# A change to a kernel

A Trainium2 kernel in raw Bass. Each change is traced through the code before it is run; then its result is given, and at the end why.

## The inputs

From the reference program:

~~~python
kernel_name = 'mk_flamingo_gated_d2_seqx_r4_99f862'
~~~

The reference program's inputs, by name, type and shape:

~~~text
x: float32 [4, 512, 512]
ctx_2048: float32 [4, 512, 512]
g_xattn: float32 [2]
g_ffn: float32 [2]
L0_ffn_w_gate: float32 [512, 8]
L0_ffn_wi_0: float32 [8, 512, 256]
L0_ffn_wi_1: float32 [8, 512, 256]
L0_ffn_wo: float32 [8, 256, 512]
L1_xattn_decay: float32 []
L1_xattn_W_in: float32 [512, 512]
L1_xattn_b_in: float32 [512]
L1_xattn_W_out: float32 [512, 512]
L1_xattn_b_out: float32 [512]
L1_xattn_gamma: float32 [512]
L1_xattn_beta: float32 [512]
L1_ffn_Wr: float32 [512, 64]
L1_ffn_router_bias: float32 [64]
L1_ffn_Wg: float32 [64, 512, 128]
L1_ffn_Wu: float32 [64, 512, 128]
L1_ffn_Wd: float32 [64, 128, 512]
L1_ffn_Sg: float32 [2, 512, 512]
L1_ffn_Su: float32 [2, 512, 512]
L1_ffn_Sd: float32 [2, 512, 512]
~~~

## The kernel

This version passes the check below. Parts that the changes do not touch are left out, as marked.

~~~python
from contextlib import ExitStack
import concourse.bass as bass
from concourse import mybir
F32 = mybir.dt.float32
F32R = mybir.dt.float32r
BF16 = mybir.dt.bfloat16
I32 = mybir.dt.int32
U32 = mybir.dt.uint32
ALU = mybir.AluOpType
ACT = mybir.ActivationFunctionType
AX = mybir.AxisListType
P = 128
B, SEQ, D = 4, 512, 512
# ... lines 14 to 16 left out
HEAD = 64
# ... lines 18 to 34 left out
def need(eng, sem, value, alone=0):
    if not isinstance(value, int):
        if alone:
            eng.wait_ge(sem, alone)
        eng.wait_ge(sem, value)
    elif value > 0:
        eng.wait_ge(sem, value)
def row(t, k):
    if isinstance(k, int):
        return t[:, k, :]
    return t[:, bass.ds(k, 1), :].rearrange("p o d -> p (o d)")
def valid(*tiles, n=TILES):
    return all(not isinstance(k, int) or 0 <= k < n for k in tiles)
def steps(eng, step, n, ring, lead, tail):
    first, last = max(-(-lead // ring), -(-4 // ring)), (n - lead) // ring
# ... lines 50 to 56 left out
def build(nc, A, out):
    ctx = ExitStack()
    with ctx:
        def sb(name, shape, dt=F32, c=ctx, side=None):
            return c.enter_context(nc.sbuf_tensor(name, shape, dt, side=side))
        bank = [ctx.enter_context(nc.psum_tensor(f"bank{n}", [P, 512], F32)) for n in range(8)]
# ... lines 63 to 66 left out
        before = sb("before", [P, P], BF16)
# ... lines 68 to 135 left out
def attention(nc, A, T):
    c = ExitStack()
    with c:
        def sb(name, shape, dt=F32):
            return c.enter_context(nc.sbuf_tensor(name, shape, dt))
        def sem(name):
            return c.enter_context(nc.semaphore(name))
        x_sb, bank = T["x_sb"], T["bank"]
        ident, identb, onesb, before = T["ident"], T["identb"], T["onesb"], T["before"]
        gates, iota_e, base0, rowid = T["gates"], T["iota_e"], T["base0"], T["rowid"]
        w01, wo0, s_w0, s_zero1 = T["w01"], T["wo0"], T["s_w0"], T["s_zero1"]
        zeros, chosen = T["zeros"], T["chosen"]
        kd = T["wout"][:].rearrange("p (s h) d -> p s h d", s=2)
        xn = sb("xn", [P, 2, D])
        q = sb("q", [P, D])
        vT = sb("vT", [P, 2, 4, 3, HEAD])
        negmax = sb("negmax", [P, 2, 8], BF16)
        probs = T["win"][:].rearrange("p (s h) d -> p s h d", s=2)
        attn = sb("attn", [P, D])
        numer = sb("numer", [P, D])
        xnT = sb("xnT", [P, DB, P])
        bn = sb("bn", [P, 2, 6])
        mv = sb("mv", [P, 2, 2])
        rstd = sb("rstd", [P, 2])
        ve, power = sb("ve", [P, 2]), sb("power0", [P, 2])
        ln1 = sb("ln1", [P, 2, 2])
        ln2 = sb("ln2", [P, 2, 2])
        logits = sb("logits", [P, E0])
        m8 = sb("m8", [P, 8])
        i8 = sb("i8", [P, 8], U32)
        idxf = sb("idxf", [P, 2])
        onehot = sb("onehot", [P, 2, E0])
        mask = sb("mask", [P, 2, E0], BF16)
        rows = sb("rows", [P, E0])
        junk = sb("junk", [P, 2, E0])
        slotf = sb("slotf", [P, 2])
        wg = sb("wg", [P, DB, E0])
        graw = sb("graw", [P, 4])
        ccol, ucol, ones = T["ccol"], T["ucol"], T["ones"]
        flip = xnT[:, 0, :]
        decay = sb("decay", [1, 4])
        kdec = sb("kdec", [1, 1])
        invt = sb("invt", [1, 1])
        crow = attn[0:1, :]
        wsel = sb("wsel", [P, B, TPB, B])
        urow = sb("urow", [B, D])
        padf, padrow = sb("padf", [P, E0]), sb("padrow", [P, E0], I32)
        cnt, ntf, nti = sb("cnt", [P, E0]), sb("ntf", [P, E0]), sb("nti", [P, E0], I32)
        cum = sb("cum", [1, E0])
        texp, tskip, trow = (sb(n, [1, L0_TILES]) for n in ("texp", "tskip", "trow"))
        csum = sb("csum", [P, 1])
        usum = sb("usum", [P, 4 * TILES])
        big = sb("big", [P, L0_TILES * E0])
        past = big[0:1, 0:L0_TILES * E0].rearrange("p (t e) -> p t e", e=E0)
        slots = usum[:, 2 * TILES:4 * TILES]
        iota_i = iota_e[0:1, 0:L0_TILES]
        bin_col, woutT = T["bin_col"], T["summary"]
        parts = ExitStack()
        k_hi, k_lo, q_parts = (parts.enter_context(nc.sbuf_tensor(n, [P, 2, 2, D], F32R)) for n in ("k_hi", "k_lo", "q_parts"))
        parts.close()
        ctx_late = sb("ctx_late", [P, TILES - 4, D])
        s_xA, s_xB, s_small = sem("xA_loaded"), sem("xB_loaded"), sem("small_loaded")
        kd_loaded = [sem("kd_loaded_even"), sem("kd_loaded_odd")]
        v_loaded = [sem("v_loaded_even"), sem("v_loaded_odd")]
        consts_ready, gates_ready = sem("consts_ready"), sem("gates_ready")
        pm_full, pm_read = sem("pm_full"), sem("pm_read")
        k_hi_ready, k_lo_ready, q_ready = sem("k_hi_ready"), sem("k_lo_ready"), sem("q_ready")
        q_hi_ready, q_split, recip_ready = sem("q_hi_ready"), sem("q_split"), sem("recip_ready")
        var_ready, ln2_ready, xn_ready = sem("var_ready"), sem("ln2_ready"), sem("xn_ready")
        ctx_loaded = [sem(f"ctx_loaded_{n}") for n in range(2)]
        ctx_summed, ln_done = sem("ctx_summed"), sem("ln_done")
        cnt_full, pad_ready, sum_full = sem("cnt_full"), sem("pad_ready"), sem("weights_sum_full")
        s_bias = sem("summary_bias_loaded")
        s_full, p_ready, p_used, qk_done = sem("s_full"), sem("p_ready"), sem("p_used"), sem("qk_done")
        sums_ready, po_read, x1_ready = sem("sums_ready"), sem("po_read"), sem("x1_ready")
        xnT_full, xnT_ready = sem("xnT_full"), sem("xnT_ready")
        lg_full, mask_ready, pos_full, pos_read = sem("lg_full"), sem("mask_ready"), sem("pos_full"), sem("pos_read")
        slot_ready = sem("slot_ready")
        scattered = T["scattered0"]
        pS, pO, pM, pT = bank[0:2], bank[2:6], bank[6], bank[7]
# ... lines 216 to 227 stand in the diff
            for h in range(2):
                for half_ in range(2):
                    eng.dma_start(kd[half_ * HEAD:half_ * HEAD + HEAD, slot, h, :], src[h]).then_inc(kd_loaded[slot], 16)
        def load_v(eng, t, slot):
            src = A["ctx_by_column"][t] if isinstance(t, int) else \
                A["ctx_by_column"][bass.ds(t, 1)].rearrange("o p h s c -> p (o h) s c")
            for h in range(2):
                eng.dma_start(vT[:, slot, :, 2 * h, :], src[:, h]).then_inc(v_loaded[slot], 16)
        def pad(eng, experts_):
            eng.wait_ge(pad_ready, 1)
            for e in experts_:
                first = eng.value_load(padrow[0:1, e:e + 1], min_val=0, max_val=TAB0_ROWS - P)
                eng.dma_start(T["tab0"][bass.ds(first, P), :], zeros[:, 0:D]).then_inc(T["s_padded"], 16)
        @block.sync
        def _(sp):
            sp.dma_start(x_sb[:, 0:NA, :], x_v[:, 0:NA, :]).then_inc(s_xA, 16)
            sp.dma_start(decay[0:1, 0:1], A["L1_xattn_decay"]).then_inc(s_small, 16)
            sp.dma_start(graw[:, 0:2], A["g_xattn"].partition_broadcast(P)).then_inc(s_small, 16)
            sp.dma_start(graw[:, 2:4], A["g_ffn"].partition_broadcast(P)).then_inc(s_small, 16)
            sp.dma_start(wg[:], A["L0_ffn_w_gate"].rearrange("(b p) e -> p b e", p=P)).then_inc(s_small, 16)
            for t in range(2):
                load_k(sp, t, t)
            sp.dma_start(x_sb[:, NA:, :], x_v[:, NA:, :]).then_inc(s_xB, 16)
            for t in range(2):
                load_v(sp, t, t)
            sp.wait_ge(consts_ready, 1)
            sp.dma_start(T["tab0"][DUMMY_ROW:, :].rearrange("(r p) d -> p r d", p=P),
                         zeros[:, 0:D].unsqueeze(1).broadcast_to([P, E0, D])).then_inc(s_zero1, 16)
            t1 = T["tab1"].rearrange("(n r p) d -> n p r d", p=P, n=ZERO_CHUNKS)
            sums = T["sums1"].rearrange("(n r p) d -> n p r d", p=P, n=E0)
            w01_v = w01[:].rearrange("p (e b) m -> p e b m", e=E0)
            wo0_v = wo0[:].rearrange("p (e b) d -> p e b d", e=E0)
            def pick(t, u):
                return t[u] if isinstance(u, int) else t[bass.ds(u, 1)].rearrange("o r d -> (o r) d")
            def behind(u):
                at = [w01_v[:, u, :, 0:M0], w01_v[:, u, :, M0:2 * M0], wo0_v[:, u]] if isinstance(u, int) else [
                    x.rearrange("p o b m -> p (o b) m") for x in (
                        w01_v[:, bass.ds(u, 1), :, 0:M0], w01_v[:, bass.ds(u, 1), :, M0:2 * M0], wo0_v[:, bass.ds(u, 1)])]
                for x, name in zip(at, ("L0_ffn_wi_0", "L0_ffn_wi_1", "L0_ffn_wo")):
                    sp.dma_start(x, pick(A[name], u).rearrange("(b p) m -> p b m", p=P)).then_inc(s_w0, 16)
                for n in range(2):
                    chunk = t1[u * 2 + n] if isinstance(u, int) else \
                        t1[bass.ds(u * 2 + n, 1)].rearrange("o p r d -> p (o r) d")
                    sp.dma_start(chunk, zeros[:].unsqueeze(1).broadcast_to(
                        [P, E1 * CAP1 // (ZERO_CHUNKS * P), XW])).then_inc(s_zero1, 16)
                chunk = sums[u] if isinstance(u, int) else sums[bass.ds(u, 1)].rearrange("o p r d -> p (o r) d")
                sp.dma_start(chunk, zeros[:, 0:D].unsqueeze(1).broadcast_to(
                    [P, B * SEQ // (E0 * P), D])).then_inc(s_zero1, 16)
            behind(0)
            with sp.Fori(1, TILES // 2) as u:
                for n in range(2):
                    t = u * 2 + n
                    sp.wait_ge(k_lo_ready, t - 1)
                    load_k(sp, t, n)
                    if n == 0:
                        behind(u)
                    sp.wait_ge(p_used, u * 16 + (n * 8 - 8))
                    load_v(sp, t, n)
            def load_context(n):
                for t in range(4 * n, 4 * n + 4):
                    sp.dma_start(ctx_at[t], c_v[:, t, :]).then_inc(ctx_loaded[min(n, 1)], 16)
            sp.dma_start(woutT[:], A["W_out_turned"].rearrange("(b p) d -> p b d", p=P)).then_inc(s_bias, 16)
            sp.dma_start(bin_col[:], A["L1_xattn_b_in"].rearrange("(b p) -> p b", p=P),
                         allow_slow_non_contiguous=True).then_inc(s_bias, 16)
            sp.wait_ge(k_lo_ready, TILES)
            load_context(0)
            sp.wait_ge(qk_done, TILES)
            for n in range(1, 4):
                load_context(n)
            sp.wait_ge(p_used, 8 * TILES)
            sp.dma_start(T["win"][:], A["W_in_turned"].rearrange("(b p) d -> p b d", p=P)).then_inc(T["s_win"], 16)
            pad(sp, range(0, 4))
        @block.gpsimd
        def _(pool):
            nc.gpsimd.memset(ident[:], 0.0)
            nc.gpsimd.memset(onesb[:], 1.0)
            nc.gpsimd.memset(zeros[:], 0.0)
            pool.drain()
            nc.gpsimd.iota(zeros[:, D:D + 1].bitcast(I32), [[0, 1]], base=NO_TOKEN, channel_multiplier=1)
            nc.gpsimd.memset(vT[:, :, :, 1, :], 1.0)
            nc.gpsimd.memset(chosen[:], 0.0)
            nc.gpsimd.memset(flip, 0.0)
            nc.gpsimd.memset(ones[:], 1.0)
            nc.gpsimd.memset(invt[:], 1.0 / SEQ)
            nc.gpsimd.memset(wsel[:], 0.0)
            nc.gpsimd.memset(power[:], -0.5)
            nc.gpsimd.iota(iota_e[:], [[1, E1]], base=0, channel_multiplier=0, allow_small_or_imprecise_dtypes=True)
            nc.gpsimd.iota(base0[:], [[E0_STRIDE, E0]], base=0, channel_multiplier=0,
                           allow_small_or_imprecise_dtypes=True)
            nc.gpsimd.iota(T["base1"][:], [[CAP1, E1]], base=0, channel_multiplier=0,
                           allow_small_or_imprecise_dtypes=True)
            nc.gpsimd.iota(rowid[:], [[0, 1]], base=0, channel_multiplier=1, allow_small_or_imprecise_dtypes=True)
            pool.drain()
            nc.gpsimd.affine_select(ident[:], ident[:], [[-1, P]], ALU.not_equal, 1.0, base=0, channel_multiplier=1)
            nc.gpsimd.affine_select(flip, flip, [[1, P]], ALU.not_equal, 1.0, base=1 - P, channel_multiplier=1)
            nc.gpsimd.affine_select(before[:], onesb[:], [[1, P]], ALU.is_ge, 0.0, base=-1, channel_multiplier=-1)
            pool.drain()
            nc.gpsimd.tensor_copy(identb[:], ident[:])
            pool.drain()
            nc.gpsimd.engine_nop().then_inc(consts_ready, 1)
            def low_half(k, h):
                s = k % 2
                pool.wait_ge(k_hi_ready, k + 1)
# ... lines 331 to 336 stand in the diff
                    for k in range(2):
                        nc.gpsimd.indirect_dma_start(
                            T["tab0"], bass.IndirectOffsetOnAxis(T["slot0"][:, i - 3, k:k + 1], 0),
                            xn[:, (i - 3) % 2, :], None).then_inc(scattered[(i - 3) % 2], 16)
                if i == TILES + 2:
                    pool.wait_ge(pad_ready, 1)
                    for e in range(6, E0):
                        nc.gpsimd.indirect_dma_start(T["tab0"], bass.IndirectOffsetOnAxis(padrow[:, e:e + 1], 0),
                                                     zeros[:, 0:D], None).then_inc(T["s_padded_too"], 16)
                if valid(i + 2):
                    s = i % 2
                    need(pool, q_split, i + 2)
                    nc.gpsimd.tensor_scalar(q[:], x_sb[:, i + 2, :], ln1[:, s, 0:1], ln1[:, s, 1:2],
                                            ALU.mult, ALU.add).then_inc(q_ready, 1)
                if valid(i + 1):
                    low_half(i + 1, 0)
                if valid(i - 1):
                    pool.wait_ge(po_read, i)
                    for n in range(2):
                        cols_ = slice(n * D // 2, (n + 1) * D // 2)
                        pool.wait_ge(recip_ready, 2 * i + n - 1)
                        nc.gpsimd.tensor_tensor(attn[:, cols_], attn[:, cols_], numer[:, cols_], ALU.mult)
                    pool.drain()
                    nc.gpsimd.tensor_tensor(x_sb[:, i - 1, :], x_sb[:, i - 1, :], attn[:],
# ... lines 361 to 366 stand in the diff
                    pool.wait_ge(var_ready, i + 4)
                    nc.gpsimd.tensor_tensor(rstd[:, a:z], ve[:, a:z], power[:, a:z], ALU.pow)
                    pool.drain()
                    for n, ln in ((0, ln2[:, (i - 1) % 2]), (1, ln1[:, (i + 3) % 2])):
                        if n in cols:
                            if n == 0:
                                need(pool, xn_ready, i - 2)
                            nc.gpsimd.tensor_copy(ln[:, 0:1], rstd[:, n:n + 1])
                            last = nc.gpsimd.tensor_scalar(ln[:, 1:2], mv[:, n, 0:1], rstd[:, n:n + 1], -1.0,
                                                           ALU.mult, ALU.mult)
                            if n == 0:
# ... lines 378 to 391 stand in the diff
            pe.wait_ge(s_small, SMALL)
            pe.wait_ge(crow_ready, 1)
            for j in range(TPB):
                last = nc.tensor.matmul(pM[:, j:j + 1], crow[0:1, j * P:j * P + P], ones[0:1, 0:1], start=True, stop=True)
            last.then_inc(col_full, 1)
            pe.wait_ge(col_ready, 1)
            nc.tensor.matmul(pM[:, 0:TPB], flip, ccol[:, 0, :], start=True, stop=True).then_inc(col_full, 1)
            pe.wait_ge(wsel_ready, 1)
            def weighted_context(tiles):
                for t in tiles:
                    if t in (0, 4):
                        pe.wait_ge(ctx_loaded[t // 4], 16 * (TILES - 4) if t else 64)
                    last = nc.tensor.matmul(pM[0:B, :], wsel[:, t // TPB, t % TPB, :], ctx_at[t],
                                            start=(t == 0), stop=(t == TILES - 1))
                if t == TILES - 1:
                    last.then_inc(ctx_summed, 1)
            def counts():
                nc.tensor.matmul(pS[0][:, 0:E0], onesb[:], mask[:, (TILES - 1) % 2, :], start=True, stop=False)
                nc.tensor.matmul(pS[0][:, 0:E0], onesb[:], chosen[:, (TILES - 1) % 2, :], start=False,
                                 stop=True).then_inc(cnt_full, 1)
            def weights_sum():
                for j in range(TPB):
                    last = nc.tensor.matmul(pS[1][:, 0:1], ccol[:, 1, j:j + 1].broadcast_to([P, P]), ones[:, 0:1],
                                            start=(j == 0), stop=(j == TPB - 1))
                last.then_inc(sum_full, 1)
            def context_columns():
                pe.wait_ge(urow_ready, 1)
                for n in range(DB):
                    last = nc.tensor.transpose(pM[:, n * B:n * B + B], urow[:, n * P:n * P + P], ident[0:B, 0:B])
                last.then_inc(uT_full, 1)
            def scores(i, s, sb_):
                for h in range(2):
                    need(pe, p_ready, i * 8 + (sb_ * 2 + h - 1))
                    for part in (k_hi, k_lo):
                        last = nc.tensor.matmul(pS[h][:], part[:, s, h, sb_ * P:sb_ * P + P], q_parts[:, s, h, :],
                                                start=(part is k_hi), stop=False)
                if sb_ == 3:
                    last.then_inc(qk_done, 1)
                if sb_ == 0:
                    need(pe, pm_read, i * 8 + 8)
                for h in range(2):
                    for t in range(4):
                        m = h * 4 + t
                        last = nc.tensor.matmul(pS[h][:, t * P:t * P + P],
                                                negmax[:, s, m:m + 1].broadcast_to([P, P]), identb[:],
                                                start=False, stop=(t == 3))
                    last.then_inc(s_full, 1)
            def values(k, s, sb_, h):
                need(pe, p_ready, k * 8 + (sb_ * 2 + h + 1))
                nc.tensor.matmul(pO[s * 2 + h][:], vT[:, s, sb_, h:h + 2, :].rearrange("p a c -> p (a c)"),
# ... lines 442 to 449 stand in the diff
                if valid(i):
                    need(pe, q_split, i + 1)
                    need(pe, k_lo_ready, i + 1)
                for b in range(4):
                    if valid(i):
                        scores(i, s, b)
                    if b > 0 and valid(i + 1):
                        rough(i + 1, o, (None, 1, 3, 5)[b])
                    if b == 1 and valid(i):
                        need(pe, po_read, i - 1)
                        pe.wait_ge(v_loaded[s], u * 32 + 32)
                    for h in range(2):
                        if b == 0 and valid(i - 1):
                            values(i - 1, o, 3, h)
                        if b > 0 and valid(i):
                            values(i, s, b - 1, h)
                        if b == 3 and h == 0 and valid(i + 1):
                            rough(i + 1, o, 6)
                    if b == 0 and valid(i - 3):
                        need(pe, mask_ready, i - 2)
                        nc.tensor.matmul(pT[:, 0:E0], before[:], mask[:, o, :], start=True, stop=False)
                        nc.tensor.matmul(pT[:, 0:E0], onesb[:], chosen[:, o, :], start=False,
                                         stop=True).then_inc(pos_full, 1)
                        if isinstance(i, int) and i == TILES + 1:
                            weights_sum()
                            weighted_context(range(6, 9))
                        if isinstance(i, int) and i == TILES + 2:
                            counts()
                    if valid(i + 1):
                        if b == 0:
                            need(pe, q_split, i + 2)
                            need(pe, k_hi_ready, i + 2)
                        rough(i + 1, o, (0, 2, 4, 7)[b])
                    if isinstance(i, int) and (i, b) == (TILES, 1):
                        weighted_context(range(0, 2))
                    if isinstance(i, int) and (i, b) == (TILES, 3):
                        weighted_context(range(2, 6))
                    if isinstance(i, int) and (i, b) == (TILES + 1, 1):
                        weighted_context(range(9, 10))
                    if isinstance(i, int) and (i, b) == (TILES + 1, 3):
                        weighted_context(range(10, 13))
                    if b == 0 and valid(i - 2):
                        need(pe, pos_read, i - 2)
                        need(pe, xn_ready, i - 1)
                        for t in range(DB):
                            last = nc.tensor.transpose(pT[:, t * P:t * P + P], xn[:, s, t * P:t * P + P], ident[:])
                        last.then_inc(xnT_full, 1)
                    if b == 2 and valid(i - 2):
                        need(pe, xnT_ready, i - 1)
                        for d in range(DB):
                            last = nc.tensor.matmul(pT[:, 0:E0], xnT[:, d, :], wg[:, d, :],
                                                    start=(d == 0), stop=(d == DB - 1))
                        last.then_inc(lg_full, 1)
            steps(pe, step, TILES, 2, 2, 3)
            weighted_context(range(13, TILES))
            context_columns()
        @block.scalar
        def _(act):
            act.wait_ge(s_small, SMALL)
            nc.scalar.activation(decay[0:1, 1:2], decay[0:1, 0:1], ACT.Exp, scale=-1.0)
            nc.scalar.activation(gates[:], graw[:], ACT.Tanh).then_inc(gates_ready, 1)
            def step(i, u, odd):
                s, o = odd, 1 - odd
                for b in range(4):
                    if valid(i):
                        for h in range(2):
                            n = b * 2 + h
                            need(act, p_used, i * 8 + (n - 3))
                            need(act, s_full, i * 8 + (n + 1))
                            nc.scalar.activation(probs[:, b % 2, h, :], pS[h][:], ACT.Exp,
                                                 scale=1.0 / HEAD).then_inc(p_ready, 1)
                    if b == 0 and valid(i - 1):
                        need(act, x1_ready, i - 1)
                        need(act, p_used, i * 8)
                        nc.scalar.copy(attn[0:HEAD, :], pO[o * 2][HEAD:P, :])
                        nc.scalar.copy(attn[HEAD:P, :], pO[o * 2 + 1][0:HEAD, :]).then_inc(sums_ready, 1)
                    if b == 1 and valid(i - 1):
                        for h in range(2):
                            hp = slice(HEAD * h, HEAD * h + HEAD)
                            last = nc.scalar.activation(numer[hp, :], pO[o * 2 + h][hp, :], ACT.Copy, scale=gates[hp, 0:1])
                        last.then_inc(po_read, 1)
                    if b == 0 and valid(i - 2):
                        need(act, xnT_full, i - 1)
                        nc.scalar.copy(xnT[:].rearrange("p d t -> p (d t)"), pT[:]).then_inc(xnT_ready, 1)
                    if b == 3 and valid(i + 2):
                        need(act, qk_done, i + 1)
                        need(act, q_ready, i + 3)
                        for h in range(2):
                            hp = slice(HEAD * h, HEAD * h + HEAD)
                            last = nc.scalar.copy(q_parts[hp, s, h, :], q[hp, :])
                        last.then_inc(q_hi_ready, 1)
                        need(act, kd_loaded[s], 64 * u + 128)
                        for h in range(2):
                            last = nc.scalar.copy(k_hi[:, s, h, :], kd[:, s, h, :])
                        last.then_inc(k_hi_ready, 1)
                    if b == 3 and valid(i - 1):
                        half_ = u + (odd - 1) // 2
                        need(act, ln2_ready, i, alone=1)
                        need(act, scattered[o], half_ * 32)
                        nc.scalar.activation(xn[:, o, :], row(x_sb, i - 1), ACT.Identity,
                                             scale=ln2[:, o, 0:1], bias=ln2[:, o, 1:2]).then_inc(xn_ready, 1)
            steps(act, step, TILES, 2, 2, 2)
            pad(act, range(4, 6))
            act.wait_ge(ctx_summed, 1)
            nc.scalar.copy(urow[:], pM[0:B, :]).then_inc(urow_ready, 1)
            act.wait_ge(uT_full, 1)
            nc.scalar.copy(ucol[:].rearrange("p n b -> p (n b)"), pM[:, 0:DB * B])
        @block.vector
        def _(dve):
            dve.wait_ge(consts_ready, 1)
            def state_weights():
                dve.wait_ge(gates_ready, 1)
                nc.vector.tensor_scalar(decay[0:1, 2:3], decay[0:1, 1:2], 1.0, None, ALU.add)
                dve.drain()
                nc.vector.reciprocal(kdec[:], decay[0:1, 2:3])
                dve.drain()
                nc.vector.tensor_tensor_scan(crow, kdec[:].broadcast_to([1, SEQ]), invt[:].broadcast_to([1, SEQ]),
                                             0.0, ALU.mult, ALU.add).then_inc(crow_ready, 1)
                dve.wait_ge(col_full, 1)
                nc.vector.tensor_copy(ccol[:, 0, :], pM[:, 0:TPB]).then_inc(col_ready, 1)
                dve.wait_ge(col_full, 2)
                for j in range(TPB):
                    nc.vector.tensor_copy(ccol[:, 1, j:j + 1], pM[:, TPB - 1 - j:TPB - j])
                dve.drain()
                for b in range(B):
                    last = nc.vector.tensor_copy(wsel[:, b, :, b], ccol[:, 1, :])
                last.then_inc(wsel_ready, 1)
            def rough_max(k, s, m):
# ... lines 578 to 584 stand in the diff
                nc.vector.tensor_copy(logits[:], pT[:, 0:E0])
                dve.drain()
                nc.vector.max(m8[:], logits[:])
            def choose(k, s):
                dve.drain()
                nc.vector.max_index(i8[:], m8[:], logits[:])
                nc.vector.tensor_copy(row(T["top0"], k), m8[:, 0:2])
                dve.drain()
                nc.vector.tensor_copy(idxf[:], i8[:, 0:2])
                dve.drain()
                for c_ in range(2):
                    nc.vector.tensor_scalar(onehot[:, c_, :], iota_e[:, 0:E0], idxf[:, c_:c_ + 1], None, ALU.is_equal)
                dve.drain()
                nc.vector.tensor_tensor(mask[:, s, :], onehot[:, 0, :], onehot[:, 1, :],
                                        ALU.add).then_inc(mask_ready, 1)
            def place(k, s):
                need(dve, pos_full, k + 1)
                nc.vector.tensor_tensor(rows[:], pT[:, 0:E0], base0[:], ALU.add).then_inc(pos_read, 1)
                nc.vector.tensor_tensor(chosen[:, 1 - s, :], chosen[:, s, :], mask[:, s, :], ALU.add)
                dve.drain()
                for c_ in range(2):
                    nc.vector.tensor_tensor_reduce(out=junk[:, c_, :], in0=onehot[:, c_, :], in1=rows[:], scale=1.0,
                                                   scalar=0.0, op0=ALU.mult, op1=ALU.add,
                                                   accum_out=slotf[:, c_:c_ + 1])
                dve.drain()
                nc.vector.tensor_copy(row(T["slot0"], k), slotf[:]).then_inc(slot_ready, 1)
            def step(i, u, odd):
                s, o = odd, 1 - odd
                if isinstance(i, int) and i == NA - 3:
                    dve.wait_ge(s_xB, 16)
                cols = [n for n, k in enumerate((i - 1, i + 3)) if valid(k)]
                for m in range(8):
                    if m == 0 and valid(i - 3):
                        place(i - 3, o)
                    if valid(i + 1):
                        rough_max(i + 1, o, m)
                    if m < 3 and valid(i - 1):
                        dve.drain()
                        need(dve, sums_ready, i)
                        cols_ = (slice(0, D // 2), slice(D // 2, 3 * D // 4), slice(3 * D // 4, D))[m]
                        last = nc.vector.reciprocal(attn[:, cols_], attn[:, cols_])
                        if m != 1:
                            last.then_inc(recip_ready, 1)
                    if m == 2 and isinstance(i, int) and i == TILES:
                        largest(i - 2)
                        choose(i - 2, s)
                    if m == 3 and valid(i + 3):
                        if isinstance(i, int):
                            dve.wait_ge(s_xA, 16)
                        nc.vector.bn_stats(bn[:, 1, :], row(x_sb, i + 3))
                    if m == 4 and cols:
                        a, z = cols[0], cols[-1] + 1
                        need(dve, ln_done, i + 3)
                        if valid(i - 1):
                            need(dve, x1_ready, i, alone=1)
                            nc.vector.bn_stats(bn[:, 0, :], row(x_sb, i - 1))
                        dve.drain()
                        for n in cols:
                            nc.vector.bn_aggr(mv[:, n, :], bn[:, n, :])
                        dve.drain()
                        nc.vector.tensor_scalar(ve[:, a:z], mv[:, a:z, 1], LN_EPS, None, ALU.add).then_inc(var_ready, 1)
                    if m == 5 and valid(i - 2) and not (isinstance(i, int) and i == TILES):
                        largest(i - 2)
                    if m == 7 and valid(i - 2) and not (isinstance(i, int) and i == TILES):
                        choose(i - 2, s)
                if isinstance(i, int) and i == -3:
                    state_weights()
            def tiles_of_experts():
                dve.wait_ge(cnt_full, 1)
                nc.vector.tensor_copy(cnt[:], pS[0][:, 0:E0])
                dve.drain()
                nc.vector.scalar_tensor_tensor(padf[:], cnt[:], rowid[:, 0:1], base0[:], ALU.add, ALU.add)
                nc.vector.tensor_scalar(nti[:], cnt[:], float(P - 1), None, ALU.add)
                dve.drain()
                nc.vector.tensor_copy(padrow[:], padf[:]).then_inc(pad_ready, 1)
                nc.vector.tensor_scalar(nti[:], nti[:], 7, None, ALU.logical_shift_right)
                dve.drain()
                nc.vector.tensor_copy(ntf[:], nti[:])
                dve.drain()
                nc.vector.tensor_tensor_scan(cum[:], ones[0:1, 0:E0], ntf[0:1, :], 0.0, ALU.mult, ALU.add)
# ... lines 665 to 668 left out
                nc.vector.tensor_reduce(texp[:], past, AX.X, ALU.add)
# ... lines 670 to 672 left out
                nc.vector.tensor_reduce(tskip[:], past, AX.X, ALU.add)
                nc.vector.tensor_scalar(trow[:], texp[:], float(E0_STRIDE), None, ALU.mult)
                dve.drain()
                nc.vector.tensor_tensor(tskip[:], iota_i, tskip[:], ALU.subtract)
# ... lines 677 to 681 left out
            def rows_of_results():
# ... lines 683 to 692 left out
                nc.vector.tensor_reduce(usum[:, 0:2 * TILES], ge, AX.X, ALU.add)
# ... lines 694 to 705 left out
def mixture0(nc, A, T):
    c = ExitStack()
    with c:
        def sb(name, shape, dt=F32):
            return c.enter_context(nc.sbuf_tensor(name, shape, dt))
        def sem(name):
            return c.enter_context(nc.semaphore(name))
# ... lines 713 to 741 left out
        def _(sp):
            def first_row(i):
                at = tinfo[0:1, i, 0:1] if isinstance(i, int) else \
                    tinfo[0:1, bass.ds(i, 1), 0:1].rearrange("p o d -> p (o d)")
                return sp.value_load(at, min_val=0, max_val=TAB0_ROWS - P)
            def step(i, u, q):
# ... lines 748 to 752 left out
                if isinstance(i, int) and i == 3:
# ... lines 754 to 770 left out
        def _(pool):
# ... lines 772 to 775 left out
            def step(i, u, q):
                e = expert(pool, tinfo, i)
                for m in range(MB):
                    need(pool, dn_hi_ready, i * MB + (m + 1))
                    nc.gpsimd.tensor_tensor(dn_lo[:, m, :], row(wo0, e * MB + m), dn_hi[:, m, :],
                                            ALU.subtract).then_inc(dn_lo_ready, 1)
            steps(pool, step, N, RING, 0, 0)
        @block.tensor
        def _(pe):
            def step(i, u, q):
# ... lines 786 to 821 left out
                if isinstance(i, int) and i == -1:
# ... lines 823 to 867 left out
        def _(dve):
            def split_up(i, e, half):
                at = slice(half * HALF, half * HALF + HALF)
                need(dve, up_hi_ready, 2 * i + (half + 1))
                nc.vector.tensor_tensor(up_lo[:, at, :], blocks(w01, e * DB + half * HALF, HALF), up_hi[:, at, :],
                                        ALU.subtract).then_inc(up_lo_ready, 1)
            def step(i, u, q):
                s, o = q % 2, 1 - q % 2
                if valid(i - 1, n=N):
# ... lines 877 to 881 left out
                    nc.vector.tensor_tensor(in_lo[:, o].rearrange("p m t -> p (m t)"), pI[o][:, 0:M0], hi,
                                            ALU.subtract).then_inc(inT_ready, 1)
                if valid(i + 1, n=N):
                    need(dve, x_hi_ready, i + 2)
                    nc.vector.tensor_tensor(x_lo[:, o].rearrange("p d t -> p (d t)"), pX[o][:],
                                            x_hi[:, o].rearrange("p d t -> p (d t)"), ALU.subtract).then_inc(x_lo_ready, 1)
                if isinstance(i, int) and i == -1:
# ... lines 889 to 907 left out
def expert(eng, tinfo, i):
    at = tinfo[0:1, i, 1:2] if isinstance(i, int) else tinfo[0:1, bass.ds(i, 1), 1:2].rearrange("p o d -> p (o d)")
    return eng.value_load(at, min_val=0, max_val=E0 - 1)
def middle(nc, A, T):
    c = ExitStack()
    with c:
        def sb(name, shape, dt=F32):
            return c.enter_context(nc.sbuf_tensor(name, shape, dt))
        def sem(name):
            return c.enter_context(nc.semaphore(name))
        x_sb, bank, ident, onesb, before = T["x_sb"], T["bank"], T["ident"], T["onesb"], T["before"]
# ... lines 919 to 991 left out
        def halves(g):
            if g == 0:
                return [(h, slice(h * SEQ // 2, (h + 1) * SEQ // 2)) for h in range(2)]
            return [(0, slice(0, SEQ))]
# ... lines 996 to 1005 left out
        def split_weights(ops, eng, n):
            w, s = SPLITS[n]
            eng.wait_ge(hi_ready, n + 1)
            return ops.tensor_tensor(w_lo[:, NSH - 1 - s, w, :], stage[w][:, s, :], w_hi[:, s, w, :], ALU.subtract)
# ... lines 1010 to 1024 left out
        def _(pool):
# ... lines 1026 to 1053 left out
            def keep_low(n):
                for j in range(TPB):
                    pool.wait_ge(fT_ready, TPB * n + j + 1)
                    cols = slice(j * P, j * P + P)
                    nc.gpsimd.tensor_tensor(flat_lo[:, :, cols], flatTt[:, j], flat_hi[:, :, cols],
                                            ALU.subtract).then_inc(fT_kept, 1)
# ... lines 1060 to 1267 left out
        def _(dve):
            nc.vector.tensor_tensor(wtmp[:, 0, :], top0[:, :, 1], top0[:, :, 0], ALU.subtract).then_inc(wexp_ready, 1)
# ... lines 1270 to 1285 left out
            def choose(g):
# ... lines 1287 to 1295 left out
                nc.vector.tensor_tensor(wt1[:], m8[:, :, 0:TOP1], m8[:, :, 0:1].broadcast_to([P, TPB, TOP1]),
                                        ALU.subtract).then_inc(less_max, 1)
# ... lines 1298 to 1308 left out
            def find(g):
# ... lines 1310 to 1314 left out
                nc.vector.tensor_reduce(posf[:], junk[:], AX.X, ALU.add)
                dve.drain()
            def place(g):
# ... lines 1318 to 1320 left out
                nc.vector.tensor_reduce(wsum[:], wt1[:], AX.X, ALU.add)
# ... lines 1322 to 1360 left out
            def attend(g):
                rooted(stat(g, 1))
                nc.vector.tensor_scalar(rstd[:], rstd[:], gates[:, 1:2], None, ALU.mult)
                for j in range(TPB):
                    nc.vector.scalar_tensor_tensor(z[:, j, :], z[:, j, :], mv[:, j, 0:1], gamma[:],
                                                   ALU.subtract, ALU.mult)
# ... lines 1367 to 1373 left out
            def keep(j):
                cols = slice(j * P, j * P + P)
# ... lines 1376 to 1381 left out
                nc.vector.tensor_tensor(flat_lo[:, :, cols], exact, flat_hi[:, :, cols], ALU.subtract).then_inc(fT_kept, 1)
# ... lines 1383 to 1402 left out
            def attend_to(a):
# ... lines 1404 to 1406 left out
                for j in tiles:
                    nc.vector.scalar_tensor_tensor(z[:, j, :], z[:, j, :], mv[:, j, 0:1], gamma[:],
                                                   ALU.subtract, ALU.mult)
# ... lines 1410 to 1545 left out
        def _(sp):
# ... lines 1547 to 1559 left out
            def store(g, ready, value):
                tiles = slice(g * TPB, g * TPB + TPB)
# ... lines 1562 to 1594 left out
def load_expert(sp, A, T, n, e):
    slot = expert_slot(T, n)
    for k, name in enumerate(("L1_ffn_Wg", "L1_ffn_Wu", "L1_ffn_Wd")):
        if isinstance(e, int):
# ... lines 1599 to 1602 left out
def experts(nc, A, T):
    c = ExitStack()
    with c:
        def sb(name, shape, dt=F32):
            return c.enter_context(nc.sbuf_tensor(name, shape, dt))
        def sem(name):
            return c.enter_context(nc.semaphore(name))
# ... lines 1610 to 1748 left out
        def _(dve):
            for i in range(E1 + 1):
                s, o = i % 2, 1 - i % 2
                if i < E1:
# ... lines 1753 to 1758 left out
                    nc.vector.tensor_tensor(h_lo[:, s, :], h[:, s, :], h_hi[:, s, :], ALU.subtract).then_inc(h_ready, 1)
                    dve.wait_ge(down_hi_ready, i + 1)
                    nc.vector.tensor_tensor(down_lo[:, s, :], slots[i % W_RING][:, 2, :], down_hi[:, s, :],
                                            ALU.subtract).then_inc(down_lo_ready, 1)
# ... lines 1763 to 1767 left out
                    nc.vector.tensor_reduce(weight[:, m:m + 1], match[:], AX.X, ALU.add)
# ... lines 1769 to 1785 left out
class SharedExperts:
    CHUNKS = NSH * HSH // P
    def __init__(self, nc, T, c, tag):
# ... lines 1789 to 1791 left out
        self.up_full, self.g_ready, self.h_ready, self.y_full, self.y_read = (
            c.enter_context(nc.semaphore(f"sh_{s}_{tag}")) for s in ("up_full", "g_ready", "h_ready", "y_full", "y_read"))
    def up(self, pe, c, n, gate, up, cols, fresh, split=None):
        nc, T = self.nc, self.T
        s, at = n // (HSH // P), (n % (HSH // P)) * P
# ... lines 1797 to 1800 left out
        for k, out in ((1, up), (0, gate)):
            for part, (w, x) in enumerate(parts):
                if split and k == 0 and part == 2:
                    need(pe, *split)
                for d in range(DB):
                    wc = slice(d * HSH + at, d * HSH + at + P)
# ... lines 1807 to 1836 left out
def kernel(**inputs):
# ... lines 1838 to 1853 left out
    turned = arrays["in_ctx_2048"].reshape(TILES, 2, HEAD, TPB, P).transpose(0, 4, 1, 3, 2)
# ... lines 1855 to 1860 left out
~~~

## The check

Each version is built for the chip and then run in the instruction-level simulator with its race detector on. The run must end, and the outputs must be finite and agree with the reference within bounds. A version can fail by a data race, a semaphore race, a deadlock, NaN or inf, wrong values, a read of memory that it has not written, or a refusal by the build. The simulator fills memory that was never written with NaN and refuses most reads of bytes that still belong to an earlier tile.

## Change 1, to the kernel above

~~~diff
--- before.py
+++ after.py
@@ -216,12 +216,15 @@
         x_v = A["x"].rearrange("b (t p) d -> p (b t) d", p=P)
         ctx_at = [T["wout"][:, n, :] for n in range(4)] + [ctx_late[:, n, :] for n in range(TILES - 4)]
         c_v = A["ctx_2048"].rearrange("b (t p) d -> p (b t) d", p=P)
+        first_rough = (pM, pO[2], pO[3], pT)
         NA = 3
         SMALL = 16 * 4
         crow_ready, col_full, col_ready = sem("crow_ready"), sem("col_full"), sem("col_ready")
         wsel_ready = sem("wsel_ready")
         urow_ready, uT_full = sem("urow_ready"), sem("uT_full")
         block = c.enter_context(nc.Block())
+        def rough_bank(k, m):
+            return first_rough[m % len(first_rough)] if isinstance(k, int) and k == 0 else pM
         def load_k(eng, t, slot):
             at = A["ctx_2048"].rearrange("b (g h c) d -> (b g) h c d", h=2, c=HEAD)
             src = at[t] if isinstance(t, int) else at[bass.ds(t, 1)].rearrange("o h c d -> h (o c) d")
@@ -331,6 +334,15 @@
                 last = nc.gpsimd.tensor_tensor(k_lo[:, s, h, :], kd[:, s, h, :], k_hi[:, s, h, :], ALU.subtract)
                 if h:
                     last.then_inc(k_lo_ready, 1)
+            def low_query(k):
+                s = k % 2
+                pool.wait_ge(q_hi_ready, k + 1)
+                pool.drain()
+                for h in range(2):
+                    hp, other = (slice(HEAD * n, HEAD * n + HEAD) for n in (h, 1 - h))
+                    last = nc.gpsimd.tensor_tensor(q_parts[other, s, h, :], q[hp, :], q_parts[hp, s, h, :], ALU.subtract)
+                last.then_inc(q_split, 1)
+                pool.drain()
             for i in range(-3, TILES + 3):
                 if valid(i - 3):
                     pool.wait_ge(slot_ready, i - 2)
@@ -361,6 +373,8 @@
                                             ALU.add).then_inc(x1_ready, 1)
                 if valid(i + 1):
                     low_half(i + 1, 1)
+                if valid(i + 2) and i < 0:
+                    low_query(i + 2)
                 cols = [n for n, k in enumerate((i - 1, i + 3)) if valid(k)]
                 if cols:
                     a, z = cols[0], cols[-1] + 1
@@ -378,14 +392,8 @@
                                 last.then_inc(ln2_ready, 1)
                     pool.drain()
                     nc.gpsimd.engine_nop().then_inc(ln_done, 1)
-                if valid(i + 2):
-                    s = i % 2
-                    pool.wait_ge(q_hi_ready, i + 3)
-                    for h in range(2):
-                        hp, other = (slice(HEAD * n, HEAD * n + HEAD) for n in (h, 1 - h))
-                        last = nc.gpsimd.tensor_tensor(q_parts[other, s, h, :], q[hp, :], q_parts[hp, s, h, :], ALU.subtract)
-                    last.then_inc(q_split, 1)
-                    pool.drain()
+                if valid(i + 2) and i >= 0:
+                    low_query(i + 2)
         @block.tensor
         def _(pe):
             pe.wait_ge(consts_ready, 1)
@@ -442,8 +450,8 @@
                                  probs[:, sb_ % 2, h, :], start=(sb_ == 0), stop=(sb_ == 3)).then_inc(p_used, 1)
             def rough(k, s, m):
                 h, t = m // 4, m % 4
-                need(pe, pm_read, k * 8 + m)
-                nc.tensor.matmul(pM[:], q_parts[:, s, h, t * P:t * P + P], k_hi[:, s, h, :],
+                need(pe, pm_read, m + 1 - len(first_rough) if isinstance(k, int) and k == 0 else k * 8 + m)
+                nc.tensor.matmul(rough_bank(k, m)[:], q_parts[:, s, h, t * P:t * P + P], k_hi[:, s, h, :],
                                  start=True, stop=True).then_inc(pm_full, 1)
             def step(i, u, odd):
                 s, o = odd, 1 - odd
@@ -578,7 +586,7 @@
                 need(dve, pm_full, k * 8 + (m + 1))
                 if m == 0:
                     need(dve, s_full, k * 8 - 8)
-                nc.vector.tensor_reduce(negmax[:, s, m:m + 1], pM[:], AX.X, ALU.max,
+                nc.vector.tensor_reduce(negmax[:, s, m:m + 1], rough_bank(k, m)[:], AX.X, ALU.max,
                                         negate=True).then_inc(pm_read, 1)
             def largest(k):
                 need(dve, lg_full, k + 1)
~~~

### Trace

1. The hunks in order:
   - Hunk 1 adds `first_rough = (pM, pO[2], pO[3], pT)`, which is banks 6, 4, 5 and 7, and the selector `rough_bank(k, m)`.
   - Hunk 2 adds `low_query(k)` on the Pool queue. It waits `q_hi_ready`, drains, writes `q_parts`, increments `q_split` and drains.
   - Hunk 3 calls `low_query(i + 2)` before the statistics block when `i < 0`.
   - Hunk 4 replaces the old block at the end of the iteration by `low_query(i + 2)` when `i >= 0`.
   - Hunk 5 changes the `pm_read` wait and the output bank of `rough`.
   - Hunk 6 changes the PSUM input of `rough_max`.

2. Names and operands. `pS, pO, pM, pT = bank[0:2], bank[2:6], bank[6], bank[7]` stands just above the new tuple, so every member exists. Each is a `[P, 512]` F32 tensor filling one 2 KiB bank, so the `pM[:]` operand shape is kept. The matmul writes one bank, and the VectorE reduction has one PSUM input, which the Trainium skill allows. Nothing new is allocated.

3. Do PE and DVE choose the same bank for tile 0? `rough(i + 1, ...)` and `rough_max(i + 1, ...)` give k = 0 only at i = -1. `steps` with ring 2 and lead 2 has `first = max(1, 2) = 2`. The second term of that `max` is 2 for ring 2 whatever the lead, so a dynamic trip starts no earlier than u = 2, and i = -1 is a plain integer on both engines. The test `isinstance(k, int) and k == 0` agrees on both sides.

4. PE order at i = -1. At b = 0 it waits `q_split` 1 and `k_hi_ready` 1, then issues m = 0. At b = 1 it issues m = 1, then 2. At b = 2 it issues m = 3, then 4. At b = 3 it issues m = 5, then 6 in the h loop, then 7. The order is 0 to 7, and DVE reads m = 0 to 7 in its own loop, so `pm_full` value m + 1 names exactly matmul m. The Trainium skill's TensorE page says MATMULs start and complete in program order, so running up to four ahead does not blur the count.

5. Is any bank overwritten before it is read? The wait value is `m + 1 - 4`.
   - m = 0 to 3 gives -3 to 0, so `need` emits nothing, and four different banks are used.
   - m = 4 waits for 1 and rewrites pM, read as m = 0.
   - m = 5 waits for 2 and rewrites pO[2].
   - m = 6 waits for 3 and rewrites pO[3].
   - m = 7 waits for 4 and rewrites pT.

   `pm_read` is attached to the `tensor_reduce` itself, so value m - 3 means the read of m - 4 is complete. While PE writes one bank, DVE may read another. Distinct banks do not collide by the skill's PSUM page.

6. What used those banks before? pM held the column matmuls. PE waits `wsel_ready` before its steps, and that increment follows the DVE copies of pM, with a drain between, so m = 0 is ordered. The printed attention code touches pO[2], pO[3] and pT no earlier. Lines 68 to 135 are left out and cannot be judged.

7. What uses the banks next? pO[2] and pO[3] are written by `values(1, 1, ...)` at i = 1, and pT by the transposes for i - 2 = 0 at i = 2. At i = 0, `scores(0, s, 0)` has `need(pe, pm_read, i * 8 + 8)`, which is 8, meaning all eight tile-0 reductions have finished. Both later writes come after that wait on the same queue. `rough(1, ..., 0)` also waits `k * 8 + m` = 8 before rewriting pM. ACT and DVE readers of pO and pT wait on `p_used`, `xnT_full` and similar increments of those later matmuls. The question of stale accumulation closes too: `values` has `start=(sb_ == 0)`, and each rough matmul has start and stop.

8. Pool at i = -3: `valid(-1)` is false, so there is no query, only statistics for tile 0. At i = -2, `q` is made from `ln1[:, 0]`, written at i = -3 and drained, and `q_ready` becomes 1. `low_query(0)` waits `q_hi_ready` 1. ACT at step -2, b = 3 needs `qk_done` -1, which emits nothing, and `q_ready` 1, then copies into `q_parts` and increments. Only then does Pool enter the statistics for tile 1.

9. Does blocking earlier close a cycle? At Pool i = -2 the query depends on ACT, which depends on `q_ready` and on nothing Pool does afterwards. DVE step -2 needs `ln_done` 1 from Pool i = -3, then gives `var_ready` 2. DVE step -1 first needs `pm_full` 1 to 5 before its m = 4 statistics. PE supplies these after `q_split` 1 and `k_hi_ready` 1, neither of which needs `var_ready` 3. DVE's `ln_done` 2 then comes from Pool i = -2, which needs only `var_ready` 2, already given.

10. Pool i = -1: `need(pool, q_split, 1)` is met, `q` is rewritten, `low_half(0, 0)` and `low_half(0, 1)` wait `k_hi_ready` 1, and `low_query(1)` waits `q_hi_ready` 2. ACT step -1 supplies it after `q_ready` 2; its `qk_done` wait is 0. Then Pool waits `var_ready` 3. DVE reaches that after rough maxima 0 to 4, and PE's m = 4 needs only `pm_read` 1. The chain ends without a loop.

11. Is data missing in the early subtraction? At i = -2 and -1 the statistics block, with its drains, no longer lies between the write of `q` and its reading. `low_query` reads `q[hp, :]` after `pool.wait_ge(q_hi_ready, k + 1)`. That wait is reached only after ACT received `q_ready` from the completed `tensor_scalar`, and `pool.drain()` follows. The high half read from `q_parts[hp, s, h, :]` is the ACT copy completed before `q_hi_ready`. The output goes to `q_parts[other, s, h, :]`, disjoint from ACT's half. Slots are 0 and 1 for tiles 0 and 1, with no earlier reader.

12. Rewriting `q` at the next iteration: ACT's read is covered by the `q_hi_ready` wait, and Pool's own read by the closing drain and `q_split`. The statistics write `ln1[:, (i + 3) % 2]`, while `q` read `ln1[:, i % 2]`, the other slot. For i = 0 to 13 the call covers tiles 2 to 15 at the old place, with `k % 2` equal to the old `i % 2` and wait `i + 3`. There are sixteen `q_split` increments in all, as before, in tile order.

13. Weighing the places: the riskiest new access is the tile-0 rough maxima in pO[2], pO[3] and pT. Reuse inside the tile closes with the `m + 1 - len(first_rough)` wait, and reuse after it with the `pm_read` wait of 8 in `scores`. The earlier query split has no dependence on the statistics it now precedes. The forecast is that the version passes, with the left-out setup lines the remaining doubt.

Verdict before the run: it passes the check (chance of passing: 92 in 100).

### Result

The version passed the check.

## Why change 1 passed

A near version failed with a data race:

~~~text
RaceCondition: Serialization hazard (Pool instruction with Q7 core 4 writing SBUF partitions 64-79 then Pool instruction with Q7 core 0 writing SBUF partitions 64-79): the earlier instruction is Pool instruction #39 and engine Pool is only synchronized with Pool instructions through #37 when the current instruction issues; two Q7 cores both reading, or both writing, the same 16 SBUF partitions at the same time can corrupt data and hang the Pool engine (seen on trn2 hardware). Make the Pool engine wait for the earlier instruction's completion before it issues the current one.
Earlier instruction:
[cut]
~~~

From that version to this one:

~~~diff
--- before.py
+++ after.py
@@ -338,4 +338,5 @@
                 s = k % 2
                 pool.wait_ge(q_hi_ready, k + 1)
+                pool.drain()
                 for h in range(2):
                     hp, other = (slice(HEAD * n, HEAD * n + HEAD) for n in (h, 1 - h))
~~~

The change holds at the early query split on the Pool queue. At i = -1 Pool issues `low_half(0, 0)` and `low_half(0, 1)`, whose `k_lo` writes span 128 partitions, so core 4 writes partitions 64-79. Then `low_query(1)` begins with h = 0 and writes `q_parts[other, ...]` from start partition 64, so core 0 writes 64-79.

The rule, from the message: Pool must wait for the first write before it issues the second. `pool.wait_ge(q_hi_ready, k + 1)` covers only `q`'s `tensor_scalar`, through `q_ready` and ACT. It does not cover the `k_lo` writes issued after that. The added `pool.drain()` does.

The near version lacks only that drain. Its message fits: synchronized through #37 (likely the `tensor_scalar`), earlier write #39 (likely `low_half(0, 1)`). It does not name the buffers. At i = -2 `low_half` is not called, so the semaphore chain suffices. In the kernel before the change, the split followed the statistics block, whose `pool.drain()` before `engine_nop` closed the same gap; the calls for i >= 0 still stand there.

The tile-0 banks hold by `m + 1 - len(first_rough)` and, later, `scores`' wait for `pm_read` 8.

On a chip. No chip run of this version is shown, and a pass in the simulator leaves that open.

The trace in hindsight. The forecast was right. Step 11 came nearest: it quotes the `pool.drain()` and notes that the statistics drains no longer intervene, but checks only the bytes of `q` and `q_parts`. It does not ask which Q7 cores write partitions 64-79 after `low_half`, the hazard that the near version's message reports. Step 13 therefore ranked the PSUM banks as the riskiest access.

Step 9 is false in "which needs only `var_ready` 2": Pool at i = -2 now also waits `q_hi_ready` 1 in `low_query(0)` before giving `ln_done` 2. The conclusion stands, since ACT supplies it from `q_ready` 1.

Step 3 leans on the left-out rest of `steps`; step 6 names its left-out lines. The pass settles both doubts for the simulator.

To carry over. When a Pool instruction on a partition subset starting at 64 is moved directly behind full-width Pool writes, check that a drain or wait covers the latest of those writes; a semaphore chain that covers only an earlier Pool instruction does not.
